# A change to a kernel

A Trainium2 kernel in raw Bass. Each change is traced through the code before it is run; then its result is given, and at the end why.

## The inputs

From the reference program:

~~~python
kernel_name = 'mk_adj_ffn_d1_adj_r2_c6b4ce'
_drawn_inputs = setup_inputs
def setup_inputs(seed: int=0):
    np.random.seed(seed)
    _w = jnp.asarray
    def _rec_inputs():
        import jax
        import jax.numpy as jnp
        _gk = jax.random.key(seed)
        x = -0.0002928 + 1 * jax.random.normal(jax.random.fold_in(_gk, 1), (32, 256, 128), jnp.float32)
        _a = jax.random.bernoulli(jax.random.fold_in(_gk, 2), 0.03125, (32, 256, 256))
        _a = jnp.logical_or(_a, jnp.swapaxes(_a, -1, -2))
        _a = jnp.logical_or(_a, jnp.eye(256, dtype=bool))
        _af = _a.astype(jnp.float32)
        adj = _af
        return (x, adj)
    x, adj = _rec_inputs()
    def _L0_gnn_setup():
        import jax, jax.numpy as jnp
        import numpy as np
        B, N, D_IN, D_OUT = (16, 512, 128, 128)
        NEG_INF = -9000000000000000.0
        LRELU_SLOPE = 0.2
        key = jax.random.key(seed)
        k1, k2, k3, k4 = jax.random.split(key, 4)
        x = jax.random.normal(k1, (B, N, D_IN), dtype=jnp.float32)
        adj_matrix = jax.random.randint(k2, (B, N, N), 0, 2).astype(jnp.float32)
        w_lim = float(np.sqrt(6.0 / (D_IN + D_OUT)))
        a_lim = float(np.sqrt(6.0 / (2 * D_OUT + 1)))
        W = jax.random.uniform(k3, (D_IN, D_OUT), minval=-w_lim, maxval=w_lim, dtype=jnp.float32)
        a = jax.random.uniform(k4, (2 * D_OUT, 1), minval=-a_lim, maxval=a_lim, dtype=jnp.float32)
        return {'x': x, 'adj_matrix': adj_matrix, 'W': W, 'a': a}
    _L0_gnn_all = _L0_gnn_setup()
    _L0_gnn_in = {k: v for k, v in _L0_gnn_all.items() if k in ('W', 'a')}
    del _L0_gnn_all
    def _L0_ffn_setup():
        import jax, jax.numpy as jnp
        import numpy as np
        TOP_K = 2
        key = jax.random.key(seed)
        ks = jax.random.split(key, 4)
        B, L, D, H, E = (8, 2048, 128, 512, 8)
        s = 0.02
        return {'x': jax.random.normal(ks[0], (B, L, D), jnp.float32), 'Wg': jax.random.normal(ks[1], (D, E), jnp.float32) * s, 'bg': jnp.zeros((E,), jnp.float32), 'W1': jax.random.normal(ks[2], (E, D, H), jnp.float32) * s, 'b1': jnp.zeros((E, H), jnp.float32), 'W2': jax.random.normal(ks[3], (E, H, D), jnp.float32) * s, 'b2': jnp.zeros((E, D), jnp.float32)}
    _L0_ffn_all = _L0_ffn_setup()
    _L0_ffn_in = {k: v for k, v in _L0_ffn_all.items() if k in ('Wg', 'bg', 'W1', 'b1', 'W2', 'b2')}
    del _L0_ffn_all
    return {'x': x, 'adj': adj, 'L0_gnn_W': _L0_gnn_in['W'], 'L0_gnn_a': _L0_gnn_in['a'], 'L0_ffn_Wg': _L0_ffn_in['Wg'], 'L0_ffn_bg': _L0_ffn_in['bg'], 'L0_ffn_W1': _L0_ffn_in['W1'], 'L0_ffn_b1': _L0_ffn_in['b1'], 'L0_ffn_W2': _L0_ffn_in['W2'], 'L0_ffn_b2': _L0_ffn_in['b2']}
def setup_inputs(seed=0):
    import zlib
    import numpy as np
    out = dict(_drawn_inputs(seed))
    spreads = {'L0_ffn_bg': (0.0, 0.1), 'L0_ffn_b1': (0.0, 0.494), 'L0_ffn_b2': (0.0, 0.1)}
    factors = {}
    for name, (base, spread) in spreads.items():
        noise = np.random.default_rng([zlib.crc32(name.encode()), seed]).standard_normal(out[name].shape)
        drawn = base * np.exp(spread * noise) if base else spread * noise
        out[name] = jnp.asarray(drawn.astype(out[name].dtype))
    for name, factor in factors.items():
        out[name] = (out[name] * factor).astype(out[name].dtype)
    return out
~~~

## The kernel

This version passes the check below. Parts that the changes do not touch are left out, as marked.

~~~python
from contextlib import ExitStack
import concourse.bass as bass
from concourse import mybir
F32 = mybir.dt.float32
F32R = mybir.dt.float32r
BF16 = mybir.dt.bfloat16
I32 = mybir.dt.int32
U32 = mybir.dt.uint32
ALU = mybir.AluOpType
ACT = mybir.ActivationFunctionType
AX = mybir.AxisListType
P = 128
G, N, D = 32, 256, 128
T = N // P
E, H, K = 8, 512, 2
C = H // P
TOK = G * N
TILES = TOK // P
ROW = D + 2
STRIDE = TOK + P
SLOTS = TOK * K // P + E
PAD_ROWS = (E) * P
XS_ROWS = E * STRIDE + PAD_ROWS
SKIP = TOK * K
NEG = -9000000000000000.0
SLOPE = 0.2
EPS = 1e-5
RB = 4
RING = 8
CH = 8
NCH = TILES // CH
SEMAPHORES = """
# ... lines 33 to 38 left out
    gate_den gate_first gates_ready onehot_ready sel_ready count_ps pos_ready posmask_ready
    slots_ready base_ready dest_ready dest_moved base_init dest_init
    w1_hi w2_hi w1_lo w2_lo
    cnt_ready over_ready ntile_ready ntri_ready cumend_ready comp_ready eid_ready span_ready
    spanmul_ready rowsum_ready tab_f tab_ready pads_done dummy_done
    xt_ps xt_hi xt_lo up_ps biased gelu_done gt_ps gt_hi gt_lo down_ps y_half y_full y_scaled
    first_add second_add stored passed_pool passed_dve
""".split()
def build(nc, x, adj, W, a, Wg, bg, W1, b1, W2, b2, out):
    xs = nc.dram_tensor("routed_rows", (XS_ROWS, ROW), F32, kind="Internal").ap()
    ytok = nc.dram_tensor("expert_out", (K * TOK, D), F32, kind="Internal").ap()
# ... lines 50 to 54 left out
    with ExitStack() as ctx:
        def sb(name, shape, dt=F32):
            return ctx.enter_context(nc.sbuf_tensor(name, shape, dt))
        s = {n: ctx.enter_context(nc.semaphore(n)) for n in SEMAPHORES}
        x_in = [ctx.enter_context(nc.semaphore(f"x_in{i}")) for i in range(2)]
        adj_in = [ctx.enter_context(nc.semaphore(f"adj_in{i}")) for i in range(2)]
        weights_in = [ctx.enter_context(nc.semaphore(f"weights_in{i}")) for i in range(C)]
        rows_sent = [ctx.enter_context(nc.semaphore(f"rows_sent{i}")) for i in range(RB)]
        tile_in = [ctx.enter_context(nc.semaphore(f"tile_in{i}")) for i in range(RING)]
        tile_out = [ctx.enter_context(nc.semaphore(f"tile_out{i}")) for i in range(RING)]
        y_in = [ctx.enter_context(nc.semaphore(f"y_in{i}")) for i in range(4)]
        bank = [ctx.enter_context(nc.psum_tensor(f"bank{i}", [P, 512], F32)) for i in range(8)]
        X = sb("X", [P, TILES, D])
# ... lines 68 to 70 left out
        ones = sb("ones", [P, P], BF16)
# ... lines 72 to 74 left out
        WT = sb("WT", [P, P])
# ... lines 76 to 104 left out
        rows = sb("rows", [P, RB, T, K, ROW])
# ... lines 106 to 114 left out
        posm = sb("posm", [P, 2, T, K, E])
        slot = sb("slot", [P, RB, T, K], I32)
        base = sb("base", [P, E])
        base0 = sb("base0", [P, E])
        dest = sb("dest", [P, T, K])
        eps_t = sb("eps_t", [P, 1])
        cnt = sb("cnt", [1, E])
        edge = sb("edge", [1, TILES])
        ntile = sb("ntile", [1, E])
        low8 = sb("low8", [1, E, E])
        ntri = sb("ntri", [1, E, E])
        cumend = sb("cumend", [1, E])
        tile_no = sb("tile_no", [1, SLOTS])
        eid = sb("eid", [1, SLOTS])
        span = sb("span", [1, E])
        rowsum = sb("rowsum", [1, SLOTS])
        row0 = sb("row0", [1, SLOTS])
        eid_i = sb("eid_i", [1, SLOTS + 8], I32)
        row_i = sb("row_i", [1, SLOTS + 8], I32)
        base_i = sb("base_i", [1, E], I32)
        pad_rows = sb("pad_rows", [P, ROW])
        spare = Wstage[:].rearrange("p k n -> p (k n)")
        taken = [0]
        def part(*shape):
            n = 1
            for d in shape:
                n *= d
            taken[0] += n
            names = "abc"[:len(shape)]
            return spare[:, taken[0] - n:taken[0]].rearrange(
                f"p ({' '.join(names)}) -> p {' '.join(names)}", **dict(zip(names, shape)))
        xt = part(RING, ROW)
        xTh = sb("xTh", [P, 2, P], F32R)
        xTl = sb("xTl", [P, 2, P], F32R)
        hb = part(2, H)
        g_sb = part(2, H)
        gTh = sb("gTh", [P, 2, H], F32R)
        gTl = sb("gTl", [P, 2, H], F32R)
        ya = part(2, D)
        yb = part(2, D)
        ys = part(RING, D)
        comp = part(SLOTS, E)[0:1]
        compm = part(SLOTS, E)[0:1]
        over = part(E, TILES)[0:1]
        def ready(eng, name, g):
            eng.wait_ge(s[name], g + 1)
        def freed(eng, name, g, depth=2):
            if not isinstance(g, int) or g >= depth:
                eng.wait_ge(s[name], g + 1 - depth)
        def alone(eng):
            eng.sem_inc(s["passed_pool" if eng is nc.gpsimd else "passed_dve"], 1)
        def steps_of(eng, start, count, unroll, lag, step, before=None):
            before = before or (lambda i: None)
            for i in range(start):
                if i % unroll == 0:
                    before(i)
                step(i, i % unroll)
            with eng.Fori(start, count - unroll + 1, unroll) as i0:
                before(i0)
                for j in range(unroll):
                    step(i0 + j, j)
            for i in range(count, count + lag):
                if i % unroll == 0:
                    before(i)
                step(i, i % unroll)
        def read_experts(eng, experts, first):
            def read(i):
                lo, hi = first, RING - 1
                if isinstance(i, int):
                    lo, hi = max(lo, -i), min(hi, SLOTS - i)
                _, values = nc.values_load_multi_w_load_instructions(
                    eid_i[0:1, bass.ds(i + lo, hi - lo)], engines=[eng.engine], min_val=0, max_val=E - 1,
                    skip_runtime_bounds_check_because="the table is made as a minimum with E - 1")
                for q in range(lo, hi):
                    experts[q] = values[q - lo]
            return read
        def on(i, lag, count):
            return not isinstance(i, int) or 0 <= i - lag < count
        def norms(u):
            if not isinstance(u, int):
                return slice(0, 2)
            return slice(0 if u < G else 1, 2 if u >= 4 else 1)
        LAST = 8
        FIRST = 12
        block = ctx.enter_context(nc.Block())
        @block.sync
        def _(sp):
            def load_x(g, b):
                freed(sp, "ln1_stats", g)
                sp.dma_start(X[:, bass.ds(g * T, T), :], x_tiles[:, bass.ds(g * T, T), :]).then_inc(x_in[b], 16)
            def load_adj(g, b):
                freed(sp, "mask_ready", g)
                sp.dma_start(adj_sb[:, b, :, :], adj_tiles[bass.ds(g, 1)].rearrange("o p t j -> (o p) t j")
                             ).then_inc(adj_in[b], 16)
            def load_weights(g, e, c):
                freed(sp, "w2_hi", g, C)
                sp.dma_start(W1s[:, bass.ds(g * P, P)],
                             W1[bass.ds(e, 1), :, c * P:(c + 1) * P].rearrange("o d h -> (o d) h")
                             ).then_inc(weights_in[c], 16)
                sp.dma_start(W2s[:, bass.ds(g, 1), :], W2_chunks[:, bass.ds(g, 1), :]).then_inc(weights_in[c], 16)
            load_x(0, 0)
            sp.dma_start(Wsb[:], W).then_inc(s["small_in"], 16)
            sp.dma_start(a_sb[:], a.rearrange("(k o) x -> o (k x)", k=2), allow_slow_non_contiguous=True).then_inc(s["small_in"], 16)
            load_x(1, 1)
            sp.dma_start(Wg_sb[:], Wg).then_inc(s["small_in"], 16)
            sp.dma_start(bg_rep[:], bg.rearrange("(o e) -> o e", o=1).to_broadcast([P, E])).then_inc(s["small_in"], 16)
            def load_graph(g, e, c):
                load_adj(g, c % 2)
                if not isinstance(g, int) or g >= 1 and g + 1 < G:
                    load_x(g + 1, (c + 1) % 2)
                load_weights(g, e, c)
# ... lines 226 to 233 left out
            sp.dma_start(b1_rep[:].rearrange("p e h -> p (e h)"),
                         b1.rearrange("(o e) h -> o (e h)", o=1).to_broadcast([P, E * H])).then_inc(s["biases_in"], 16)
            sp.dma_start(b2_rep[:].rearrange("p e h -> p (e h)"),
                         b2.rearrange("(o e) h -> o (e h)", o=1).to_broadcast([P, E * D])).then_inc(s["biases_in"], 16)
            sp.wait_ge(s["consts_made"], 1)
            for t in range(E):
                sp.dma_start(xs[E * STRIDE + t * P:E * STRIDE + (t + 1) * P, :], pad_rows[:]).then_inc(s["pads_done"], 16)
            sp.wait_ge(s["tab_ready"], 1)
            for e in range(E):
                r = sp.value_load(base_i[0:1, e:e + 1], min_val=0, max_val=E * STRIDE - P)
                sp.dma_start(xs[bass.ds(r, P), :], pad_rows[:]).then_inc(s["pads_done"], 16)
            sp.wait_ge(s["pads_done"], 16 * 2 * E)
            for b in range(RB):
                sp.wait_ge(rows_sent[b], 16 * T * K * G // RB)
            def load_tile(i, b):
                r = sp.value_load(row_i[0:1, bass.ds(i, 1)], min_val=0, max_val=XS_ROWS - P)
                if not isinstance(i, int) or i >= RING:
                    sp.wait_ge(tile_out[b], (i - b) * 2)
                sp.dma_start(xt[:, b, :], xs[bass.ds(r, P), :]).then_inc(tile_in[b], 16)
            steps_of(sp, RING, SLOTS, RING, 0, load_tile)
            for b in range(RING):
                sp.wait_ge(tile_out[b], 16 * SLOTS // RING)
# ... lines 256 to 272 left out
        def _(pool):
            pool.memset(ident[:], 0.0)
            pool.memset(tri[:], 0.0)
            pool.memset(ones[:], 1.0)
            pool.memset(eps_t[:], EPS)
            pool.memset(pad_rows[:, 0:D + 1], 0.0)
            pool.memset(pad_rows[:, D + 1:D + 2].bitcast(I32), SKIP)
            pool.memset(low8[:], 0.0)
            pool.memset(rows[:], 0.0).then_inc(s["ident_zero"], 1)
            pool.wait_ge(s["ident_zero"], 1)
            pool.affine_select(out=ident[:], in_=ident[:], compare_op=ALU.not_equal, fill=1.0, base=0,
                               pattern=[[-1, P]], channel_multiplier=1)
            pool.affine_select(out=tri[:], in_=tri[:], compare_op=ALU.is_ge, fill=1.0, base=0,
                               pattern=[[-1, P]], channel_multiplier=1)
            pool.affine_select(out=low8[:], in_=low8[:], compare_op=ALU.is_gt, fill=1.0, base=0,
                               pattern=[[-1, E], [1, E]], channel_multiplier=0)
            pool.iota(iota_e[:], pattern=[[1, E]], base=0, channel_multiplier=0,
                      allow_small_or_imprecise_dtypes=True)
            pool.iota(base0[:], pattern=[[STRIDE, E]], base=0, channel_multiplier=0,
                      allow_small_or_imprecise_dtypes=True)
            pool.iota(edge[:], pattern=[[P, TILES]], base=0, channel_multiplier=0,
                      allow_small_or_imprecise_dtypes=True)
            pool.iota(tile_no[:], pattern=[[1, SLOTS]], base=0, channel_multiplier=0,
                      allow_small_or_imprecise_dtypes=True)
            pool.iota(row0[:], pattern=[[P, SLOTS]], base=0, channel_multiplier=0,
                      allow_small_or_imprecise_dtypes=True)
            pool.iota(dest[:], pattern=[[P, T], [TOK, K]], base=0, channel_multiplier=1,
                      allow_small_or_imprecise_dtypes=True).then_inc(s["consts_made"], 1)
            def send_rows(g, b):
                if not isinstance(g, int) or g >= RB:
                    pool.wait_ge(rows_sent[b], (g - b) * 16)
                if not isinstance(g, int) or g >= 1:
                    pool.wait_ge(s["dest_moved"], g)
                alone(pool)
                pool.tensor_copy(rows[:, b, :, :, D + 1].bitcast(I32), dest[:]).then_inc(s["dest_ready"], 1)
                ready(pool, "w1_hi", g)
                alone(pool)
                pool.tensor_tensor(W1lo[:, bass.ds(g * P, P)], W1s[:, bass.ds(g * P, P)],
                                   W1hi[:, bass.ds(g * P, P)].bitcast(F32), ALU.subtract).then_inc(s["w1_lo"], 1)
                ready(pool, "w2_hi", g)
                alone(pool)
                pool.tensor_tensor(W2hl[:, bass.ds(g, 1), 1, :].rearrange("p o d -> p (o d)"),
                                   W2s[:, bass.ds(g, 1), :].rearrange("p o d -> p (o d)"),
                                   W2hl[:, bass.ds(g, 1), 0, :].rearrange("p o d -> p (o d)").bitcast(F32),
                                   ALU.subtract).then_inc(s["w2_lo"], 1)
                ready(pool, "dest_ready", g)
                alone(pool)
                pool.tensor_scalar(dest[:], dest[:], float(N), None, ALU.add).then_inc(s["dest_moved"], 1)
                ready(pool, "slots_ready", g)
                alone(pool)
                for t in range(T):
                    for k in range(K):
                        pool.indirect_dma_start(xs, bass.IndirectOffsetOnAxis(ap=slot[:, b, t, k:k + 1], axis=0),
                                                rows[:, b, t, k, :], None).then_inc(rows_sent[b], 16)
            pool.wait_ge(s["consts_made"], 1)
            steps_of(pool, RB, G, RB, 0, send_rows)
            def send_tile(i, b):
                ready(pool, "y_scaled", i)
                alone(pool)
                pool.indirect_dma_start(ytok, bass.IndirectOffsetOnAxis(ap=xt[:, b, D + 1:D + 2].bitcast(I32), axis=0),
                                        ys[:, b, :], None, bounds_check=SKIP - 1, oob_is_err=False
                                        ).then_inc(tile_out[b], 16)
            steps_of(pool, RING, SLOTS, RING, 0, send_tile)
        @block.tensor
        def _(pe):
            pe.wait_ge(s["consts_made"], 1)
            pe.wait_ge(s["small_in"], 64)
            nc.tensor.transpose(bank[0][:, 0:P], Wsb[:], ident[:]).then_inc(s["wt_ps"], 1)
            pe.wait_ge(s["wt_sb"], 1)
            nc.tensor.matmul(bank[1][:, 0:2], WT[:], a_sb[:], start=True, stop=True).then_inc(s["wa_ps"], 1)
            pe.wait_ge(s["wrep_ready"], 3)
            def transpose_xhat(g, b):
                ready(pe, "xhat_ready", g)
                freed(pe, "xhat_t_sb", g, 1)
                for t in range(T):
                    m = nc.tensor.transpose(bank[0][:, t * P:(t + 1) * P], xhat[:, b, t, :], ident[:])
                m.then_inc(s["xhat_t_ps"], 1)
# ... lines 350 to 363 left out
            def transpose_p(g, b):
                ready(pe, "p_ready", g)
                freed(pe, "p_t_sb", g, 1)
                for j in range(T):
                    for t in range(T):
                        m = nc.tensor.transpose(bank[3][:, j * N + t * P:j * N + (t + 1) * P],
                                                p_sb[:, b, t, j * P:(j + 1) * P], ident[:])
                m.then_inc(s["p_t_ps"], 1)
            def attend(g, b):
                ready(pe, "p_t_sb", g)
                freed(pe, "x1_ready", g, 1)
                for t in range(T):
                    for j in range(T):
                        m = nc.tensor.matmul(bank[4][:, t * D:(t + 1) * D], pT[:, b, j, t * P:(t + 1) * P],
                                             h_sb[:, b, j, 0:D], start=(j == 0), stop=(j == T - 1))
                m.then_inc(s["attn_ps"], 1)
            def transpose_xn(g, b, rb):
                ready(pe, "rows_ready", g)
                freed(pe, "xn_t_sb", g, 1)
                for t in range(T):
                    m = nc.tensor.transpose(bank[5][:, t * P:(t + 1) * P], rows[:, rb, t, 0, 0:D], ident[:])
                m.then_inc(s["xn_t_ps"], 1)
            def gate(g, b):
                ready(pe, "xn_t_sb", g)
                freed(pe, "logits_sb", g, 1)
                for t in range(T):
                    m = nc.tensor.matmul(bank[6][:, t * E:(t + 1) * E], xnT[:, b, t * P:(t + 1) * P], Wg_sb[:],
                                         start=True, stop=True)
                m.then_inc(s["logits_ps"], 1)
            def count(g, b):
                ready(pe, "sel_ready", g)
                freed(pe, "base_ready", g, 1)
                c = bank[7]
                nc.tensor.matmul(c[:, 0:E], tri[:], sel[:, b, 0, :], start=True, stop=True)
                nc.tensor.matmul(c[:, E:2 * E], tri[:], sel[:, b, 1, :], start=True, stop=False)
                nc.tensor.matmul(c[:, E:2 * E], ones[:], sel[:, b, 0, :], start=False, stop=True)
                nc.tensor.matmul(c[:, 2 * E:3 * E], ones[:], sel[:, b, 0, :], start=True, stop=False)
                nc.tensor.matmul(c[:, 2 * E:3 * E], ones[:], sel[:, b, 1, :], start=False, stop=True
                                 ).then_inc(s["count_ps"], 1)
            def first_layer(i, j):
# ... lines 404 to 408 left out
                if on(i, 6, G):
                    transpose_xn(i - 6, b, (j - 6) % RB)
                if on(i, 4, G):
                    attend(i - 4, b)
# ... lines 413 to 416 left out
                if on(i, 7, G):
                    count(i - 7, 1 - b)
            steps_of(pe, FIRST, G, RB, LAST, first_layer)
            pe.wait_ge(s["tab_ready"], 1)
            pe.wait_ge(s["base_ready"], G)
            pe.wait_ge(s["w1_lo"], G)
            pe.wait_ge(s["w2_lo"], G)
            def turn_x(i, b, r):
                pe.wait_ge(tile_in[r], (i - r) * 2 + 16)
                freed(pe, "xt_lo", i)
                nc.tensor.transpose(bank[b][:, 0:P], xt[:, r, 0:D], ident[:]).then_inc(s["xt_ps"], 1)
            def up(i, b, e):
                ready(pe, "xt_lo", i)
                freed(pe, "biased", i)
                hi, lo = W1hi[:, bass.ds(e * H, H)], W1lo[:, bass.ds(e * H, H)]
                o = bank[2 + b]
                nc.tensor.matmul(o[:], xTh[:, b, :], hi, start=True, stop=False)
                nc.tensor.matmul(o[:], xTh[:, b, :], lo, start=False, stop=False)
                nc.tensor.matmul(o[:], xTl[:, b, :], hi, start=False, stop=True).then_inc(s["up_ps"], 1)
            def turn_g(i, b):
                ready(pe, "gelu_done", i)
                freed(pe, "gt_lo", i)
                for c in range(C):
                    m = nc.tensor.transpose(bank[4 + b][:, c * P:(c + 1) * P], g_sb[:, b, c * P:(c + 1) * P], ident[:])
                m.then_inc(s["gt_ps"], 1)
# ... lines 442 to 454 left out
            def expert_step(i, j):
                b = j % 2
                if on(i, 0, SLOTS):
                    turn_x(i, b, j)
                if on(i, 1, SLOTS):
                    up(i - 1, 1 - b, experts[j - 1])
                if on(i, 2, SLOTS):
                    turn_g(i - 2, b)
                if on(i, 3, SLOTS):
                    down(i - 3, 1 - b, experts[j - 3])
# ... lines 465 to 481 left out
            def norm1(g, b):
                ready(act, "shift_ready", g)
                freed(act, "xhat_t_ps", g)
                for t in range(T):
                    m = nc.scalar.activation(xhat[:, b, t, :], X[:, bass.ds(g * T + t, 1), :].rearrange("p o d -> p (o d)"),
                                             ACT.Identity, bias=shift[:, b, t:t + 1], scale=root[:, b, 2, 0, t:t + 1])
                m.then_inc(s["xhat_ready"], 1)
# ... lines 489 to 504 left out
            def exps(g, b, t):
                if t == 0:
                    ready(act, "negmax_ready", g)
                    freed(act, "p_t_ps", g)
                    freed(act, "rinv_ready", g)
                m = nc.scalar.activation(p_sb[:, b, t, :], relu_sb[:, b, t, :], ACT.Exp, bias=nmax[:, b, t:t + 1],
                                         accum_out=psums[:, b, t:t + 1])
                if t == T - 1:
                    m.then_inc(s["p_ready"], 1)
            def copy_out(g, b, ps, dst, src, done, user):
                ready(act, ps, g)
                freed(act, user, g)
                nc.scalar.activation(dst, src, ACT.Copy).then_inc(s[done], 1)
            def gate_exp(g, b):
                ready(act, "gap_ready", g)
                nc.scalar.activation(gap[:, b, 1, :], gap[:, b, 0, :], ACT.Exp).then_inc(s["gap_exp"], 1)
            def split_weights(g, c):
                act.wait_ge(weights_in[c], (g - c) * 8 + 32)
                nc.scalar.activation(W1hi[:, bass.ds(g * P, P)], W1s[:, bass.ds(g * P, P)], ACT.Copy
                                     ).then_inc(s["w1_hi"], 1)
                nc.scalar.activation(W2hl[:, bass.ds(g, 1), 0, :].rearrange("p o d -> p (o d)"),
                                     W2s[:, bass.ds(g, 1), :].rearrange("p o d -> p (o d)"), ACT.Copy
                                     ).then_inc(s["w2_hi"], 1)
# ... lines 528 to 555 left out
            def expert_step(i, j):
                b = j % 2
                if on(i, 0, SLOTS):
                    ready(act, "xt_ps", i)
                    freed(act, "up_ps", i)
                    nc.scalar.activation(xTh[:, b, :], bank[b][:, 0:P], ACT.Copy).then_inc(s["xt_hi"], 1)
                if on(i, 5, SLOTS):
                    n, r = i - 5, (j - 5) % RING
                    ready(act, "y_full", n)
                    if isinstance(i, int):
                        if n >= RING:
                            act.wait_ge(tile_out[r], n // RING * 16)
                    else:
                        act.wait_ge(tile_out[r], (i - j) * 2 - (0 if j >= 5 else 16))
                    nc.scalar.activation(ys[:, r, :], yb[:, 1 - b, :], ACT.Copy, scale=xt[:, r, D:D + 1]
                                         ).then_inc(s["y_scaled"], 1)
                if on(i, 2, SLOTS):
                    ready(act, "gt_ps", i - 2)
                    freed(act, "down_ps", i - 2)
                    nc.scalar.activation(gTh[:, b, :], bank[4 + b][:], ACT.Copy).then_inc(s["gt_hi"], 1)
                if on(i, 1, SLOTS):
                    ready(act, "biased", i - 1)
                    freed(act, "gt_ps", i - 1)
                    nc.scalar.activation(g_sb[:, 1 - b, :], hb[:, 1 - b, :], ACT.Gelu).then_inc(s["gelu_done"], 1)
            steps_of(act, 2 * RING, SLOTS, RING, 5, expert_step)
        @block.vector
        def _(dve):
            dve.wait_ge(s["consts_made"], 1)
            dve.tensor_copy(ident16[:], ident[:]).then_inc(s["wrep_ready"], 1)
            dve.tensor_copy(base[:], base0[:]).then_inc(s["base_init"], 1)
            dve.wait_ge(s["wa_ps"], 1)
            dve.tensor_scalar(Waug[:, D:D + 2], bank[1][:, 0:2], 1.0 - SLOPE, None, ALU.mult).then_inc(s["wrep_ready"], 1)
            dve.tensor_copy(Waug[:, 0:D], Wsb[:]).then_inc(s["wa_sb"], 1)
            dve.tensor_copy(wa2[:], bank[1][:, 1:2].to_broadcast([P, P])).then_inc(s["wrep_ready"], 1)
            dve.wait_ge(s["wa_sb"], 1)
            dve.wait_ge(s["base_init"], 1)
            def xg(g, t):
                return X[:, bass.ds(g * T + t, 1), :].rearrange("p o d -> p (o d)")
            def stats(g, b, norm, done, t):
                m = dve.bn_stats(stat[:, b, norm, t, :], xg(g, t))
                if t == T - 1:
                    m.then_inc(s[done], 1)
            def moments(i, b):
                n = norms(i)
                if n.start == 0:
                    ready(dve, "ln1_stats", i)
                if n.stop == 2:
                    ready(dve, "ln2_stats", i - 4)
                alone(dve)
                for q in range(n.start, n.stop):
                    for t in range(T):
                        m = dve.bn_aggr(mean_var[:, b, q, t, :], stat[:, b, q, t, :])
                m.then_inc(s["moments_ready"], 1)
            def newton(u, b, step):
                n = norms(u)
                src, dst, num, op, done, wait = [
                    (mean_var[:, b, n, :, 1], 2, EPS, ALU.add, "newton1", "root_ready"),
                    (root[:, b, 2, n, :], 3, -0.5, ALU.mult, "newton2", "newton1"),
                    (root[:, b, 3, n, :], 2, 1.5, ALU.add, "rstd_ready", "newton2")][step]
                ready(dve, wait, u)
                dve.scalar_tensor_tensor(out=root[:, b, dst, n, :], in0=src, scalar=num, in1=root[:, b, 1, n, :],
                                         op0=op, op1=ALU.mult).then_inc(s[done], 1)
            def make_shift(g, b):
                ready(dve, "rstd_ready", g)
                dve.scalar_tensor_tensor(out=shift[:, b, :], in0=mean_var[:, b, 0, :, 0], scalar=-1.0,
                                         in1=root[:, b, 2, 0, :], op0=ALU.mult, op1=ALU.mult
                                         ).then_inc(s["shift_ready"], 1)
            def norm2(g, rb, t, u):
                if t == 0:
                    ready(dve, "rstd_ready", g + 4)
                    if not isinstance(g, int) or g >= RB:
                        dve.wait_ge(rows_sent[rb], (g - rb) * 16)
                m = dve.tensor_scalar(rows[:, rb, t, :, 0:D], X[:, bass.ds(g * T + t, 1), :].to_broadcast([P, K, D]),
                                      mean_var[:, u, 1, t, 0:1], root[:, u, 2, 1, t:t + 1], ALU.subtract, ALU.mult)
                if t == T - 1:
                    m.then_inc(s["rows_ready"], 1)
            def make_mask(g, b):
                dve.wait_ge(adj_in[b], (g - b) * 8 + 16)
                freed(dve, "dst_ps", g)
                dve.tensor_scalar(mask[:, b, :, :], adj_sb[:, b, :, :], 0.0, NEG / SLOPE, ALU.is_le, ALU.mult
                                  ).then_inc(s["mask_ready"], 1)
            def row_maxima(g, b):
                ready(dve, "relu_sb", g)
                ready(dve, "dst_sb", g)
                alone(dve)
                for t in range(T):
                    m = dve.tensor_tensor_reduce(relu_sb[:, b, t, :], relu_sb[:, b, t, :], dst_sb[:, b, t, :],
                                                 1.0, -3.0e38, ALU.add, ALU.max, emax[:, b, t:t + 1])
                m.then_inc(s["e_max"], 1)
            def negate_max(g, b):
                ready(dve, "e_max", g)
                dve.tensor_scalar(nmax[:, b, :], emax[:, b, :], -1.0, None, ALU.mult).then_inc(s["negmax_ready"], 1)
            def invert_sums(g, b):
                ready(dve, "p_ready", g)
                dve.reciprocal(rinv[:, b, :], psums[:, b, :]).then_inc(s["rinv_ready"], 1)
            def residual(g, b, t):
                if t == 0:
                    ready(dve, "rinv_ready", g)
                    ready(dve, "attn_ps", g)
                m = dve.scalar_tensor_tensor(out=xg(g, t), in0=bank[4][:, t * D:(t + 1) * D],
                                             scalar=rinv[:, b, t:t + 1], in1=xg(g, t), op0=ALU.mult, op1=ALU.add)
                if t == T - 1:
                    m.then_inc(s["x1_ready"], 1)
            def add_gate_bias(g, b):
                ready(dve, "logits_ps", g)
                dve.tensor_tensor(lg[:, b, :, :], bank[6][:, 0:T * E].rearrange("p (t e) -> p t e", t=T),
                                  bg_rep[:].rearrange("p (x e) -> p x e", x=1).to_broadcast([P, T, E]), ALU.add
                                  ).then_inc(s["logits_sb"], 1)
            def top_values(g, b):
                ready(dve, "logits_sb", g)
                alone(dve)
                for t in range(T):
                    m = dve.max(top[:, b, t, :], lg[:, b, t, :])
                m.then_inc(s["top_ready"], 1)
            def top_indices(g, b):
                ready(dve, "top_ready", g)
                alone(dve)
                dve.tensor_tensor(gap[:, b, 0, :], top[:, b, :, 1], top[:, b, :, 0], ALU.subtract
                                  ).then_inc(s["gap_ready"], 1)
                for t in range(T):
                    m = dve.max_index(topi[:, b, t, :], top[:, b, t, :], lg[:, b, t, :])
                m.then_inc(s["index_ready"], 1)
            def copy_picks(g, b):
                ready(dve, "index_ready", g)
                dve.tensor_copy(pick[:, b, :, :], topi[:, b, :, 0:K]).then_inc(s["picks_ready"], 1)
            def one_hot(g, b):
                ready(dve, "picks_ready", g)
                dve.tensor_tensor(hot[:, b, :, :, :].rearrange("p t k e -> p (t k) e"),
                                  iota_e[:].rearrange("p (x e) -> p x e", x=1).to_broadcast([P, T * K, E]),
                                  pick[:, b, :, :].rearrange("p t (k x) -> p (t k) x", x=1).to_broadcast([P, T * K, E]),
                                  ALU.is_equal).then_inc(s["onehot_ready"], 1)
            def select(g, b):
                ready(dve, "onehot_ready", g)
                freed(dve, "count_ps", g)
                dve.tensor_tensor(sel[:, b, :, :], hot[:, b, :, 0, :], hot[:, b, :, 1, :], ALU.add
                                  ).then_inc(s["sel_ready"], 1)
            def gates(g, b, rb, step):
                if step == 0:
                    ready(dve, "gap_exp", g)
                    dve.tensor_scalar(gap[:, b, 2, :], gap[:, b, 1, :], 1.0, None, ALU.add).then_inc(s["gate_den"], 1)
                if step == 1:
                    ready(dve, "gate_den", g)
                    dve.reciprocal(rows[:, rb, :, 0, D], gap[:, b, 2, :]).then_inc(s["gate_first"], 1)
                if step == 2:
                    ready(dve, "gate_first", g)
                    dve.tensor_tensor(rows[:, rb, :, 1, D], rows[:, rb, :, 0, D], gap[:, b, 1, :], ALU.mult
                                      ).then_inc(s["gates_ready"], 1)
            def place(g, b, rb, step):
                if step == 0:
                    ready(dve, "count_ps", g)
                    if not isinstance(g, int) or g >= 1:
                        dve.wait_ge(s["base_ready"], g)
                    dve.tensor_tensor(pos[:, b, :, :], bank[7][:, 0:T * E].rearrange("p (t e) -> p t e", t=T),
                                      base[:].rearrange("p (x e) -> p x e", x=1).to_broadcast([P, T, E]), ALU.add
                                      ).then_inc(s["pos_ready"], 1)
                if step == 1:
                    ready(dve, "pos_ready", g)
                    dve.tensor_tensor(base[:], bank[7][:, 2 * E:3 * E], base[:], ALU.add).then_inc(s["base_ready"], 1)
                    for t in range(T):
                        m = dve.tensor_tensor(posm[:, b, t, :, :], hot[:, b, t, :, :],
# ... lines 716 to 723 left out
            def first_layer(i, j):
# ... lines 725 to 783 left out
                if sum_on:
                    ready(dve, "x1_ready", i - 4)
                    alone(dve)
                    stats(i - 4, b, 1, "ln2_stats", 0)
                    stats(i - 4, b, 1, "ln2_stats", 1)
                if on(i, 0, G + 4):
                    moments(i, b)
            steps_of(dve, FIRST, G, RB, LAST, first_layer)
            dve.wait_ge(s["base_ready"], G)
            dve.tensor_tensor(cnt[:], base[0:1, :], base0[0:1, :], ALU.subtract).then_inc(s["cnt_ready"], 1)
            dve.tensor_copy(base_i[:], base[0:1, :]).then_inc(s["tab_f"], 1)
            dve.wait_ge(s["cnt_ready"], 1)
            dve.tensor_tensor(over[:], cnt[:].rearrange("o (e x) -> o e x", x=1).to_broadcast([1, E, TILES]),
                              edge[:].rearrange("o (x n) -> o x n", x=1).to_broadcast([1, E, TILES]),
                              ALU.is_gt).then_inc(s["over_ready"], 1)
            dve.wait_ge(s["over_ready"], 1)
            dve.tensor_reduce(ntile[:], over[:], AX.X, ALU.add).then_inc(s["ntile_ready"], 1)
            dve.wait_ge(s["ntile_ready"], 1)
            dve.tensor_tensor(ntri[:], low8[:], ntile[:].rearrange("o (x e) -> o x e", x=1).to_broadcast([1, E, E]),
                              ALU.mult).then_inc(s["ntri_ready"], 1)
            dve.tensor_scalar(span[:], ntile[:], -float(P), float(STRIDE), ALU.mult, ALU.add
                              ).then_inc(s["span_ready"], 1)
            dve.wait_ge(s["ntri_ready"], 1)
            dve.tensor_reduce(cumend[:], ntri[:], AX.X, ALU.add).then_inc(s["cumend_ready"], 1)
            dve.wait_ge(s["cumend_ready"], 1)
            dve.tensor_tensor(comp[:], tile_no[:].rearrange("o (n x) -> o n x", x=1).to_broadcast([1, SLOTS, E]),
                              cumend[:].rearrange("o (x e) -> o x e", x=1).to_broadcast([1, SLOTS, E]),
                              ALU.is_ge).then_inc(s["comp_ready"], 1)
            dve.wait_ge(s["comp_ready"], 1)
            dve.wait_ge(s["span_ready"], 1)
            dve.tensor_reduce(eid[:], comp[:], AX.X, ALU.add).then_inc(s["eid_ready"], 1)
            dve.tensor_tensor(compm[:], comp[:], span[:].rearrange("o (x e) -> o x e", x=1).to_broadcast([1, SLOTS, E]),
                              ALU.mult).then_inc(s["spanmul_ready"], 1)
            dve.wait_ge(s["spanmul_ready"], 1)
            dve.tensor_reduce(rowsum[:], compm[:], AX.X, ALU.add).then_inc(s["rowsum_ready"], 1)
            dve.wait_ge(s["eid_ready"], 1)
            dve.tensor_scalar(eid_i[:, 0:SLOTS], eid[:], float(E - 1), None, ALU.min).then_inc(s["tab_f"], 1)
            dve.wait_ge(s["rowsum_ready"], 1)
            dve.tensor_tensor(row_i[:, 0:SLOTS], rowsum[:], row0[:], ALU.add).then_inc(s["tab_f"], 1)
            dve.wait_ge(s["tab_f"], 3)
            dve.nop().then_inc(s["tab_ready"], 1)
            dve.wait_ge(s["biases_in"], 32)
            def expert_step(i, j):
                b = j % 2
                if on(i, 3, SLOTS):
                    ready(dve, "gt_hi", i - 3)
                    dve.tensor_tensor(gTl[:, 1 - b, :], bank[5 - b][:], gTh[:, 1 - b, :].bitcast(F32), ALU.subtract
                                      ).then_inc(s["gt_lo"], 1)
                if on(i, 0, SLOTS):
                    ready(dve, "xt_hi", i)
                    dve.tensor_tensor(xTl[:, b, :], bank[b][:, 0:P], xTh[:, b, :].bitcast(F32), ALU.subtract
                                      ).then_inc(s["xt_lo"], 1)
                if on(i, 1, SLOTS):
                    n, q, e = i - 1, 1 - b, experts[j - 1]
                    ready(dve, "up_ps", n)
                    freed(dve, "gelu_done", n)
                    dve.tensor_tensor(hb[:, q, :], bank[2 + q][:],
                                      b1_rep[:, bass.ds(e, 1), :].rearrange("p o h -> p (o h)"), ALU.add
                                      ).then_inc(s["biased"], 1)
                if on(i, 4, SLOTS):
                    n, e = i - 4, experts[j - 4]
                    ready(dve, "down_ps", n)
                    dve.tensor_tensor(ya[:, b, :], bank[6 + b][:, 0:D],
                                      b2_rep[:, bass.ds(e, 1), :].rearrange("p o h -> p (o h)"), ALU.add
                                      ).then_inc(s["y_half"], 1)
                    ready(dve, "y_half", n)
                    freed(dve, "y_scaled", n)
                    dve.tensor_tensor(yb[:, b, :], bank[6 + b][:, D:2 * D], ya[:, b, :], ALU.add
                                      ).then_inc(s["y_full"], 1)
# ... lines 853 to 855 left out
            for c in range(NCH):
                xc = X[:, c * CH:(c + 1) * CH, :].rearrange("p n d -> p (n d)")
                dve.wait_ge(y_in[c % 4], 32 * (c // 4 + 1))
                dve.tensor_tensor(xc, xc, ybuf[:, (c % 4) * 2, :], ALU.add).then_inc(s["first_add"], 1)
                dve.wait_ge(s["first_add"], c + 1)
                dve.tensor_tensor(xc, xc, ybuf[:, (c % 4) * 2 + 1, :], ALU.add).then_inc(s["second_add"], 1)
_INS = ['x', 'adj', 'L0_gnn_W', 'L0_gnn_a', 'L0_ffn_Wg', 'L0_ffn_bg', 'L0_ffn_W1', 'L0_ffn_b1', 'L0_ffn_W2', 'L0_ffn_b2']
def kernel(**inputs):
# ... lines 864 to 869 left out
    for name in _INS:
        v = _np.ascontiguousarray(inputs[name])
        arrays[f"in_{name}_dram"] = v
        args.append(nc.dram_tensor(f"in_{name}_dram", v.shape, _mybir.dt.from_np(v.dtype), kind="ExternalInput").ap())
    args.append(nc.dram_tensor("out_dram", (G, N, D), _mybir.dt.float32, kind="ExternalOutput").ap())
# ... lines 875 to 878 left out
~~~

## The check

Each version is built for the chip and then run in the instruction-level simulator with its race detector on. The run must end, and the outputs must be finite and agree with the reference within bounds. A version can fail by a data race, a semaphore race, a deadlock, NaN or inf, wrong values, a read of memory that it has not written, or a refusal by the build. The simulator fills memory that was never written with NaN and refuses most reads of bytes that still belong to an earlier tile. The race detector takes semaphore waits and drains, with what follows from them, as order. Queue order serves between TensorE's matmuls and transposes, except in the row-tile case below; on another engine it does not order a compute instruction's write after an earlier compute instruction's read, whatever the distance. It also counts as data races, when nothing orders them, two engines on one PSUM bank and 32-partition quadrant, reads included; two matmuls from different row tiles of one tiling mode into one bank and quadrant; and two Pool instructions in which different Q7 cores both read or both write the same 16 partitions, the cores being counted from each operand's start partition. A wait on an engine's compute instruction covers its earlier compute instructions. Most reads of SBUF or PSUM bytes last written under another tensor's name are refused, padding included.

## Change 1, to the kernel above

~~~diff
--- before.py
+++ after.py
@@ -39,8 +39,8 @@
     gate_den gate_first gates_ready onehot_ready sel_ready count_ps pos_ready posmask_ready
     slots_ready base_ready dest_ready dest_moved base_init dest_init
     w1_hi w2_hi w1_lo w2_lo
-    cnt_ready over_ready ntile_ready ntri_ready cumend_ready comp_ready eid_ready span_ready
-    spanmul_ready rowsum_ready tab_f tab_ready pads_done dummy_done
+    ends_ready over_ready ntile_ps ntile_ready weigh_ready cumend_ps cumend_ready past_ready sums_ps
+    tab_ready pads_done
     xt_ps xt_hi xt_lo up_ps biased gelu_done gt_ps gt_hi gt_lo down_ps y_half y_full y_scaled
     first_add second_add stored passed_pool passed_dve
 """.split()
@@ -118,16 +118,14 @@
         base0 = sb("base0", [P, E])
         dest = sb("dest", [P, T, K])
         eps_t = sb("eps_t", [P, 1])
-        cnt = sb("cnt", [1, E])
-        edge = sb("edge", [1, TILES])
-        ntile = sb("ntile", [1, E])
-        low8 = sb("low8", [1, E, E])
-        ntri = sb("ntri", [1, E, E])
-        cumend = sb("cumend", [1, E])
-        tile_no = sb("tile_no", [1, SLOTS])
-        eid = sb("eid", [1, SLOTS])
-        span = sb("span", [1, E])
-        rowsum = sb("rowsum", [1, SLOTS])
+        edge = sb("edge", [P, 1])
+        upto = sb("upto", [E, E])
+        over = sb("over", [P, E], BF16)
+        ntile = sb("ntile", [E, 1])
+        cumend = sb("cumend", [E, 1])
+        weigh = sb("weigh", [E, 2])
+        tile_no = sb("tile_no", [E, SLOTS])
+        past = sb("past", [E, SLOTS])
         row0 = sb("row0", [1, SLOTS])
         eid_i = sb("eid_i", [1, SLOTS + 8], I32)
         row_i = sb("row_i", [1, SLOTS + 8], I32)
@@ -153,9 +151,6 @@
         ya = part(2, D)
         yb = part(2, D)
         ys = part(RING, D)
-        comp = part(SLOTS, E)[0:1]
-        compm = part(SLOTS, E)[0:1]
-        over = part(E, TILES)[0:1]
         def ready(eng, name, g):
             eng.wait_ge(s[name], g + 1)
         def freed(eng, name, g, depth=2):
@@ -238,15 +233,19 @@
             sp.wait_ge(s["consts_made"], 1)
             for t in range(E):
                 sp.dma_start(xs[E * STRIDE + t * P:E * STRIDE + (t + 1) * P, :], pad_rows[:]).then_inc(s["pads_done"], 16)
-            sp.wait_ge(s["tab_ready"], 1)
+            sp.wait_ge(s["ends_ready"], 1)
+            _, ends = nc.values_load_multi_w_load_instructions(
+                base_i[0:1, :], engines=[sp.engine], min_val=0, max_val=E * STRIDE - P,
+                skip_runtime_bounds_check_because="a region has room for every token and these rows")
             for e in range(E):
-                r = sp.value_load(base_i[0:1, e:e + 1], min_val=0, max_val=E * STRIDE - P)
-                sp.dma_start(xs[bass.ds(r, P), :], pad_rows[:]).then_inc(s["pads_done"], 16)
+                sp.dma_start(xs[bass.ds(ends[e], P), :], pad_rows[:]).then_inc(s["pads_done"], 16)
+            sp.wait_ge(s["tab_ready"], 2)
             sp.wait_ge(s["pads_done"], 16 * 2 * E)
             for b in range(RB):
                 sp.wait_ge(rows_sent[b], 16 * T * K * G // RB)
             def load_tile(i, b):
-                r = sp.value_load(row_i[0:1, bass.ds(i, 1)], min_val=0, max_val=XS_ROWS - P)
+                r = nc.values_load(row_i[0:1, bass.ds(i, 1)], engines=[sp.engine], min_val=0, max_val=XS_ROWS - P,
+                                   skip_runtime_bounds_check_because="made from whole tiles of the regions")
                 if not isinstance(i, int) or i >= RING:
                     sp.wait_ge(tile_out[b], (i - b) * 2)
                 sp.dma_start(xt[:, b, :], xs[bass.ds(r, P), :]).then_inc(tile_in[b], 16)
@@ -277,20 +276,21 @@
             pool.memset(eps_t[:], EPS)
             pool.memset(pad_rows[:, 0:D + 1], 0.0)
             pool.memset(pad_rows[:, D + 1:D + 2].bitcast(I32), SKIP)
-            pool.memset(low8[:], 0.0)
+            pool.memset(upto[:], 0.0)
+            pool.memset(weigh[:], 1.0)
             pool.memset(rows[:], 0.0).then_inc(s["ident_zero"], 1)
             pool.wait_ge(s["ident_zero"], 1)
             pool.affine_select(out=ident[:], in_=ident[:], compare_op=ALU.not_equal, fill=1.0, base=0,
                                pattern=[[-1, P]], channel_multiplier=1)
             pool.affine_select(out=tri[:], in_=tri[:], compare_op=ALU.is_ge, fill=1.0, base=0,
                                pattern=[[-1, P]], channel_multiplier=1)
-            pool.affine_select(out=low8[:], in_=low8[:], compare_op=ALU.is_gt, fill=1.0, base=0,
-                               pattern=[[-1, E], [1, E]], channel_multiplier=0)
+            pool.affine_select(out=upto[:], in_=upto[:], compare_op=ALU.is_gt, fill=1.0, base=0,
+                               pattern=[[-1, E]], channel_multiplier=1)
             pool.iota(iota_e[:], pattern=[[1, E]], base=0, channel_multiplier=0,
                       allow_small_or_imprecise_dtypes=True)
             pool.iota(base0[:], pattern=[[STRIDE, E]], base=0, channel_multiplier=0,
                       allow_small_or_imprecise_dtypes=True)
-            pool.iota(edge[:], pattern=[[P, TILES]], base=0, channel_multiplier=0,
+            pool.iota(edge[:], pattern=[[0, 1]], base=0, channel_multiplier=P,
                       allow_small_or_imprecise_dtypes=True)
             pool.iota(tile_no[:], pattern=[[1, SLOTS]], base=0, channel_multiplier=0,
                       allow_small_or_imprecise_dtypes=True)
@@ -298,13 +298,7 @@
                       allow_small_or_imprecise_dtypes=True)
             pool.iota(dest[:], pattern=[[P, T], [TOK, K]], base=0, channel_multiplier=1,
                       allow_small_or_imprecise_dtypes=True).then_inc(s["consts_made"], 1)
-            def send_rows(g, b):
-                if not isinstance(g, int) or g >= RB:
-                    pool.wait_ge(rows_sent[b], (g - b) * 16)
-                if not isinstance(g, int) or g >= 1:
-                    pool.wait_ge(s["dest_moved"], g)
-                alone(pool)
-                pool.tensor_copy(rows[:, b, :, :, D + 1].bitcast(I32), dest[:]).then_inc(s["dest_ready"], 1)
+            def weights_lo(g):
                 ready(pool, "w1_hi", g)
                 alone(pool)
                 pool.tensor_tensor(W1lo[:, bass.ds(g * P, P)], W1s[:, bass.ds(g * P, P)],
@@ -315,6 +309,13 @@
                                    W2s[:, bass.ds(g, 1), :].rearrange("p o d -> p (o d)"),
                                    W2hl[:, bass.ds(g, 1), 0, :].rearrange("p o d -> p (o d)").bitcast(F32),
                                    ALU.subtract).then_inc(s["w2_lo"], 1)
+            def send_rows(g, b):
+                if not isinstance(g, int) or g >= RB:
+                    pool.wait_ge(rows_sent[b], (g - b) * 16)
+                if not isinstance(g, int) or g >= 1:
+                    pool.wait_ge(s["dest_moved"], g)
+                alone(pool)
+                pool.tensor_copy(rows[:, b, :, :, D + 1].bitcast(I32), dest[:]).then_inc(s["dest_ready"], 1)
                 ready(pool, "dest_ready", g)
                 alone(pool)
                 pool.tensor_scalar(dest[:], dest[:], float(N), None, ALU.add).then_inc(s["dest_moved"], 1)
@@ -325,7 +326,12 @@
                         pool.indirect_dma_start(xs, bass.IndirectOffsetOnAxis(ap=slot[:, b, t, k:k + 1], axis=0),
                                                 rows[:, b, t, k, :], None).then_inc(rows_sent[b], 16)
             pool.wait_ge(s["consts_made"], 1)
-            steps_of(pool, RB, G, RB, 0, send_rows)
+            def pool_step(i, j):
+                if on(i, 0, G):
+                    weights_lo(i)
+                if on(i, RB, G):
+                    send_rows(i - RB, j)
+            steps_of(pool, 2 * RB, G, RB, RB, pool_step)
             def send_tile(i, b):
                 ready(pool, "y_scaled", i)
                 alone(pool)
@@ -417,8 +423,16 @@
                 if on(i, 7, G):
                     count(i - 7, 1 - b)
             steps_of(pe, FIRST, G, RB, LAST, first_layer)
-            pe.wait_ge(s["tab_ready"], 1)
-            pe.wait_ge(s["base_ready"], G)
+            pe.wait_ge(s["over_ready"], 1)
+            nc.tensor.matmul(bank[7][0:E, 32:33], over[:], ones[:, 0:1], start=True, stop=True).then_inc(s["ntile_ps"], 1)
+            pe.wait_ge(s["ntile_ready"], 1)
+            nc.tensor.matmul(bank[7][0:E, 33:34], upto[:], ntile[:], start=True, stop=True).then_inc(s["cumend_ps"], 1)
+            pe.wait_ge(s["weigh_ready"], 1)
+            pe.wait_ge(s["past_ready"], 1)
+            nc.tensor.matmul(bank[7][0:1, 64:64 + SLOTS], weigh[:, 0:1], past[:], start=True, stop=True)
+            nc.tensor.matmul(bank[7][0:1, 64 + SLOTS:64 + 2 * SLOTS], weigh[:, 1:2], past[:], start=True, stop=True
+                             ).then_inc(s["sums_ps"], 1)
+            pe.wait_ge(s["tab_ready"], 2)
             pe.wait_ge(s["w1_lo"], G)
             pe.wait_ge(s["w2_lo"], G)
             def turn_x(i, b, r):
@@ -790,38 +804,23 @@
                     moments(i, b)
             steps_of(dve, FIRST, G, RB, LAST, first_layer)
             dve.wait_ge(s["base_ready"], G)
-            dve.tensor_tensor(cnt[:], base[0:1, :], base0[0:1, :], ALU.subtract).then_inc(s["cnt_ready"], 1)
-            dve.tensor_copy(base_i[:], base[0:1, :]).then_inc(s["tab_f"], 1)
-            dve.wait_ge(s["cnt_ready"], 1)
-            dve.tensor_tensor(over[:], cnt[:].rearrange("o (e x) -> o e x", x=1).to_broadcast([1, E, TILES]),
-                              edge[:].rearrange("o (x n) -> o x n", x=1).to_broadcast([1, E, TILES]),
-                              ALU.is_gt).then_inc(s["over_ready"], 1)
-            dve.wait_ge(s["over_ready"], 1)
-            dve.tensor_reduce(ntile[:], over[:], AX.X, ALU.add).then_inc(s["ntile_ready"], 1)
-            dve.wait_ge(s["ntile_ready"], 1)
-            dve.tensor_tensor(ntri[:], low8[:], ntile[:].rearrange("o (x e) -> o x e", x=1).to_broadcast([1, E, E]),
-                              ALU.mult).then_inc(s["ntri_ready"], 1)
-            dve.tensor_scalar(span[:], ntile[:], -float(P), float(STRIDE), ALU.mult, ALU.add
-                              ).then_inc(s["span_ready"], 1)
-            dve.wait_ge(s["ntri_ready"], 1)
-            dve.tensor_reduce(cumend[:], ntri[:], AX.X, ALU.add).then_inc(s["cumend_ready"], 1)
+            dve.tensor_copy(base_i[:], base[0:1, :]).then_inc(s["ends_ready"], 1)
+            dve.scalar_tensor_tensor(out=over[:], in0=base[:], scalar=edge[:, 0:1], in1=base0[:],
+                                     op0=ALU.subtract, op1=ALU.is_gt).then_inc(s["over_ready"], 1)
+            dve.wait_ge(s["ntile_ps"], 1)
+            dve.tensor_copy(ntile[:], bank[7][0:E, 32:33]).then_inc(s["ntile_ready"], 1)
+            dve.tensor_scalar(weigh[:, 1:2], bank[7][0:E, 32:33], -float(P), float(STRIDE), ALU.mult, ALU.add
+                              ).then_inc(s["weigh_ready"], 1)
+            dve.wait_ge(s["cumend_ps"], 1)
+            dve.tensor_copy(cumend[:], bank[7][0:E, 33:34]).then_inc(s["cumend_ready"], 1)
             dve.wait_ge(s["cumend_ready"], 1)
-            dve.tensor_tensor(comp[:], tile_no[:].rearrange("o (n x) -> o n x", x=1).to_broadcast([1, SLOTS, E]),
-                              cumend[:].rearrange("o (x e) -> o x e", x=1).to_broadcast([1, SLOTS, E]),
-                              ALU.is_ge).then_inc(s["comp_ready"], 1)
-            dve.wait_ge(s["comp_ready"], 1)
-            dve.wait_ge(s["span_ready"], 1)
-            dve.tensor_reduce(eid[:], comp[:], AX.X, ALU.add).then_inc(s["eid_ready"], 1)
-            dve.tensor_tensor(compm[:], comp[:], span[:].rearrange("o (x e) -> o x e", x=1).to_broadcast([1, SLOTS, E]),
-                              ALU.mult).then_inc(s["spanmul_ready"], 1)
-            dve.wait_ge(s["spanmul_ready"], 1)
-            dve.tensor_reduce(rowsum[:], compm[:], AX.X, ALU.add).then_inc(s["rowsum_ready"], 1)
-            dve.wait_ge(s["eid_ready"], 1)
-            dve.tensor_scalar(eid_i[:, 0:SLOTS], eid[:], float(E - 1), None, ALU.min).then_inc(s["tab_f"], 1)
-            dve.wait_ge(s["rowsum_ready"], 1)
-            dve.tensor_tensor(row_i[:, 0:SLOTS], rowsum[:], row0[:], ALU.add).then_inc(s["tab_f"], 1)
-            dve.wait_ge(s["tab_f"], 3)
-            dve.nop().then_inc(s["tab_ready"], 1)
+            dve.tensor_scalar(past[:], tile_no[:], cumend[:, 0:1], None, ALU.is_ge).then_inc(s["past_ready"], 1)
+            dve.wait_ge(s["sums_ps"], 1)
+            dve.tensor_scalar(eid_i[:, 0:SLOTS], bank[7][0:1, 64:64 + SLOTS], float(E - 1), None, ALU.min
+                              ).then_inc(s["tab_ready"], 1)
+            dve.tensor_tensor(row_i[:, 0:SLOTS], bank[7][0:1, 64 + SLOTS:64 + 2 * SLOTS], row0[:], ALU.add
+                              ).then_inc(s["tab_ready"], 1)
+            dve.wait_ge(s["tab_ready"], 2)
             dve.wait_ge(s["biases_in"], 32)
             def expert_step(i, j):
                 b = j % 2
~~~

### Trace

1. Hunks in order.
- Semaphores: the table names are replaced; new are `ends_ready ntile_ps weigh_ready cumend_ps past_ready sums_ps`. `dummy_done` and others go.
- Buffers: `edge` [128,1], `upto` [8,8], `over` [128,8] bf16, `ntile` and `cumend` [8,1], `weigh` [8,2], `tile_no` and `past` [8,136]. `comp`, `compm` and `over` leave the spare region.
- SP: waits on `ends_ready`, loads eight ends at once, then waits `tab_ready` 2; `load_tile` uses `values_load`.
- Pool constants: memsets of `upto` and `weigh`, a select on `upto`, an iota on `edge`.
- Pool loop: `weights_lo(i)` and `send_rows(i - RB)`, with start 8 and lag 4.
- PE: four matmuls into `bank[7]`, columns 32, 33, 64..199 and 200..335; the `base_ready` wait goes.
- DVE: the table is rebuilt from those columns; `tab_ready` now reaches 2.

2. Values of the counts. `edge` has pattern step 0 and multiplier 128, so partition p holds 128p. `over[p,e]` is `base - 128p > base0`, that is, count > 128p. Its sum over 128 partitions is ceil(count/128) while the count is at most 16384, and an expert gets at most 8192 tokens. `base` is the same on every partition, since its increments come from a matmul with `ones`. Zeros and ones are exact in bf16. Correct.

3. Prefix sum. The select on `upto` evaluates p - j and keeps 0 where that is > 0, so `upto[p,j]` = 1 for p <= j. The matmul contracts over p: cumend[m] = sum of ntile[k], k <= m. The removed `low8` gave the same inclusive sum. `past[e,n]` is n >= cumend[e]; weighing with 1 gives the expert number, and weighing with 8320 - 128*ntile gives the jump in rows. The last column used is 335, inside the 512 fp32 of one bank. The values agree with the old table.

4. Legality and first writes. `over` and `ones` are both bf16; `upto`/`ntile` and `weigh`/`past` are both fp32. Each DVE instruction takes at most one PSUM tensor: `row_i` reads `bank[7]` and `row0` from SBUF. Pool writes only SBUF. `weigh[:, 0:1]` is written by the memset, `weigh[:, 1:2]` later by DVE, after it waited on `consts_made`. Nothing is read unwritten among the new names.

5. Pool loop by hand. i = 0..3 does only weights 0..3. i = 4..7 does weights 4..7 and sends 0..3. The loop starts at 8 and runs i0 = 8, 12, ..., 28; at i0 = 8 it sends graphs 4..7 with `rows_sent[b]` >= 16*4 = 64, one graph's four DMAs of 16. At i = 32..35 it sends 28..31. All weights 0..31 and graphs 0..31 are covered. Could it hang? Sending graph g now needs `w1_hi` of g+4, and the `norm2` of g+4 needs that send. The weight split itself waits only on `weights_in`; its place in ACT's `first_layer` is left out, so no cycle follows from the printed lines.

6. Reuse of the spare region. SP writes `xt` over staged weights after all `rows_sent`. `weights_lo(31)` is issued at i = 31, before `send_rows(27)`, whose wait on `dest_ready` 28 covers the earlier Pool subtractions. The later DMAs follow that wait. Closed, and firmer than before. DVE's old table writes into the spare region have gone with `comp`, `compm` and `over`.

7. The removed PE wait `base_ready` G. PE's first new write into `bank[7]` follows `over_ready` 1. DVE issues `over` after its wait on `base_ready` 32, and a wait on `over_ready` covers the earlier DVE reads of the counts. The first matmul is closed by `pe.wait_ge(s["over_ready"], 1)`.

8. The second matmul. DVE, after `ntile_ps`:
 `dve.tensor_copy(ntile[:], bank[7][0:E, 32:33]).then_inc(s["ntile_ready"], 1)`
 then `dve.tensor_scalar(weigh[:, 1:2], bank[7][0:E, 32:33], ...).then_inc(s["weigh_ready"], 1)`.
PE: `pe.wait_ge(s["ntile_ready"], 1)`, then the matmul into `bank[7][0:E, 33:34]`. Is the second DVE read over before PE writes? `ntile_ready` becomes 1 when the copy completes. The wait covers that copy and what lies before it, not the `tensor_scalar` behind it.

9. Is there another order between them? PE waits on `weigh_ready` only after the `cumend_ps` matmul. DVE waits on `cumend_ps` only after it has issued `weigh`, so that does not order the read ahead of the matmul either. No path leads from the end of the `weigh` read to the matmul, nor from the matmul to the start of that read. Both touch `bank[7]`, partitions 0..7, quadrant 0. Columns 32 and 33 differ, but "the Trainium skill" under "PSUM — Partial Sum Buffer" states that a TensorE write and a VectorE read in one bank and quadrant collide even at disjoint columns, and that the guard must be by bank and quadrant. The check counts this pair as a data race.

10. The remaining pairs. The read of column 33 comes after `cumend_ps`; the next PE write waits on `past_ready`, which follows it. Both reads of the sums come after `sums_ps`, and PE goes on only at `tab_ready` 2, before `down` reaches bank 7. SP's `row_i` reads wait for 2 as well. `base_i` is written before `ends_ready`. The pad writes ran beside the row sends before too, and lie past every region's count. Whatever threshold ACT uses for `tab_ready` lies in left-out lines, if it waits there at all.

11. Weighing. Arithmetic, shapes and the Pool loop hold. The one fault is the unordered pair of step 9, reached on every run, since no wait separates the two instructions. A refusal by the build or a hang through unseen ACT order is only possible. The forecast is a data race on bank 7, quadrant 0, between the `weigh` read and the `cumend` matmul.

Verdict before the run: it fails with a data race (chance of passing: 4 in 100).

### Result

The version failed with a data race.

~~~text
PsumBankConflict: PSUM bank conflict (core 0): PE WRITE(bank7) and the earlier DVE READ(bank7) both use PSUM bank 7, partitions 0-31, and nothing orders them: the earlier instruction is DVE instruction #1301 and engine PE is only synchronized with DVE instructions through #1300.
Prior Instruction I-5414 : DVE TensorScalarPtr out=[dt.float32@weigh_set+1:[[2, 8], [1, 1]]] in=[dt.float32@bank7_set+32:[[512, 8], [1, 1]], -128, 8320] op0=AluOpType.mult reverse0=False op1=AluOpType.add reverse1=False apply_transpose=False is_tensor_scalar_addr=False is_scalar_tensor_tensor=False is_tensor_tensor_scan=False negate_second_output=False  update:S[weigh_ready]++1
Current Instruction I-1881 :  PE Matmult wait:S[ntile_ready]>=1 out=[dt.float32@bank7_set+33:[[512, 8], [1, 1]]] in=[dt.float32@ntile_set:[[1, 8], [1, 1]], dt.float32@upto_set:[[8, 8], [1, 8]]] start_tensor_calc=True stop_tensor_calc=True tile_size=(32, 32) tile_position=(0, 0)  update:S[cumend_ps]++1
~~~

## Trying a fix

Steps 8 and 9 found this pair. I-5414, DVE #1301, is the `weigh` read of bank 7 column 32; I-1881 is the PE write of column 33. Its wait `ntile_ready` 1 reaches only DVE #1300, the `ntile` copy. The matmul must wait on `weigh_ready` too.

~~~diff
--- before.py
+++ after.py
@@ -427,6 +427,6 @@
             nc.tensor.matmul(bank[7][0:E, 32:33], over[:], ones[:, 0:1], start=True, stop=True).then_inc(s["ntile_ps"], 1)
             pe.wait_ge(s["ntile_ready"], 1)
+            pe.wait_ge(s["weigh_ready"], 1)
             nc.tensor.matmul(bank[7][0:E, 33:34], upto[:], ntile[:], start=True, stop=True).then_inc(s["cumend_ps"], 1)
-            pe.wait_ge(s["weigh_ready"], 1)
             pe.wait_ge(s["past_ready"], 1)
             nc.tensor.matmul(bank[7][0:1, 64:64 + SLOTS], weigh[:, 0:1], past[:], start=True, stop=True)
~~~

`weigh_ready` rises when the `tensor_scalar` completes, so both DVE reads of column 32 end before the matmul into column 33. DVE issues that instruction before waiting on `cumend_ps`, so no cycle arises. The later matmuls that read `weigh` stay behind the same wait. The table's other bank 7 exchanges are already closed by `over_ready`, `ntile_ps`, `cumend_ps`, `past_ready`, `sums_ps` and `tab_ready`. The remaining risk is a fault hidden behind this one, such as a threshold for `tab_ready` in the left-out ACT lines. Chance of passing: 88 in 100.

The patched version passed the check.

The pass confirms the missing order: with both waits ahead of it, the `cumend` matmul starts after both reads of column 32. The patch cures the fault (it was not run on a chip) and keeps the whole change. It gives up the overlap of the `weigh` read with that matmul, which the rule does not allow in one bank and quadrant. Issuing the `weigh` instruction before the `ntile` copy would do as well, as `ntile_ready` would then cover both; that order was not run.

## Why change 1 failed

The deciding rule is in the check and in the Trainium skill's PSUM page: two engines on one bank and 32-partition quadrant conflict, disjoint columns included. Before the change DVE built the table from SBUF alone, and PE stayed out until `tab_ready`.

The hazard is real on a chip. The PSUM page gives a `PSUM_COLLISION` error and says that colliding readers mostly get wrong data, less of it for smaller footprints; here the reader takes one column and makes the row weights from it. Whether the two accesses overlap in time on silicon was not tested.

The trace in hindsight. Steps 8 and 9 decide it and hold: they name the pair and the absence of an order in either direction. Recounted: `SLOTS` is 136, so the sums take columns 64 to 335; the Pool loop runs from 8 to 28 by 4 and the tail sends graphs 28 to 31; the first wait on `rows_sent` in that loop is for 64.

Step 5 left open a hang through the unseen place of the ACT weight split. The patched version keeps that Pool loop and passed, so the doubt is settled for the simulator. Step 6 rests on the left-out lines that place the staged weights in the spare region, and step 10 leaves ACT's table wait open; the pass raises no fault there either.

To carry over. When a computation moves to PSUM, check that every two accesses by different engines to one bank and quadrant are ordered, even if the columns differ. Where one result has two readers on an engine and TensorE writes there next, its wait must cover the last reader, not just the first.
